# A change to a kernel

A Trainium2 kernel in raw Bass. Each change is traced through the code before it is run; then its result is given, and at the end why.

## The inputs

From the reference program:

~~~python
kernel_name = 'mk_recurrent_d2_jaxref_r8_71ac75'
~~~

The reference program's inputs, by name, type and shape:

~~~text
L0_attn_x: float32 [4, 1024, 128]
L0_attn_W_in: float32 [128, 512]
L0_attn_conv_w: float32 [256, 4]
L0_attn_conv_b: float32 [256]
L0_attn_W_x: float32 [256, 96]
L0_attn_W_dt: float32 [64, 256]
L0_attn_b_dt: float32 [256]
L0_attn_A_log: float32 [256, 16]
L0_attn_D_param: float32 [256]
L0_attn_W_out: float32 [256, 128]
L0_ffn_gate_w: float32 [8, 128]
L0_ffn_w1: float32 [8, 128, 352]
L0_ffn_w2: float32 [8, 352, 128]
L0_ffn_w3: float32 [8, 128, 352]
L0_ffn_sw1: float32 [128, 192]
L0_ffn_sw2: float32 [192, 128]
L0_ffn_sw3: float32 [128, 192]
L1_attn_queries: float32 [4, 32, 128]
L1_attn_combiners: float32 [4, 128, 32]
L1_ffn_gate_w: float32 [8, 128]
L1_ffn_w_gate: float32 [8, 128, 176]
L1_ffn_w_up: float32 [8, 128, 176]
L1_ffn_w_down: float32 [8, 176, 128]
L1_ffn_sw_gate: float32 [128, 176]
L1_ffn_sw_up: float32 [128, 176]
L1_ffn_sw_down: float32 [176, 128]
L1_ffn_shared_gate_w: float32 [1, 128]
~~~

## The kernel

This version passes the check below. Parts that the changes do not touch are left out, as marked.

~~~python
from contextlib import ExitStack
import concourse.bass as bass
from concourse import mybir
F32 = mybir.dt.float32
U32 = mybir.dt.uint32
ALU = mybir.AluOpType
ACT = mybir.ActivationFunctionType
AX = mybir.AxisListType.X
P = 128
NB, L = 4, 1024
CT = L // P
HALF = 512
CH = NB * L // HALF
HT = HALF // P
NS = 16
DI = 256
DK = DI // P
R = 64
NE = 8
TOPK = 2
H0, S0, H1 = 352, 192, 176
HID = {(0, "routed"): H0, (0, "shared"): S0, (1, "routed"): H1, (1, "shared"): H1}
TILES = (TOPK * L + NE * (P - 1)) // P
YROWS = (TILES + CT) * P
GB = 2
NG = NS // GB
EPS = 1e-5
STEPS = CH * NS
def chunks(width):
    return [min(P, width - a) for a in range(0, width, P)]
def make_plan():
    extras = {}
    def at(step, *stage):
        extras.setdefault(step, []).append(stage)
    avail = {}
    def front(l, b, s, per_step):
        at(s, "norm", l, b)
        at(s + 1, "xT", l, b, 0)
        at(s + 1, "xT", l, b, 1)
        at(s + 1, "logits", l, b)
        at(s + 2, "top", l, b)
        at(s + 3, "route", l, b)
        at(s + 3, "rank", l, b)
        at(s + 4, "slots", l, b)
        for i in range(TOPK * CT):
            at(s + 4 + i // per_step, "scatter", l, b, i)
        if l == 1:
            at(s + 3, "gram", b)
            at(s + 4, "mixmat", b)
            at(s + 5, "attn", b, 0)
            at(s + 6, "attn", b, 1)
        avail[l, b, "shared"] = s + 2
        avail[l, b, "routed"] = s + 5 + TOPK * CT // per_step
    def mixer_front(q, s):
        for k in range(DK):
            at(s, "xs", q, k)
        at(s + 1, "conv", q, 0)
        at(s + 2, "conv", q, 1)
        at(s + 3, "xc", q)
        at(s + 4, "dbl", q)
        at(s + 5, "ct", q)
        at(s + 6, "dtr", q)
        at(s + 7, "soft", q)
        at(s + 8, "dt", q)
    for q in range(1, CH):
        mixer_front(q, 16 * (q - 1) + 5)
    for q in range(CH):
        at(16 * q + 13, "z", q, 0)
        at(16 * q + 14, "z", q, 1)
    for b in range(1, NB):
        at(32 * (b - 1) + 1, "xload", b)
        front(0, b, 32 * (b - 1) + 1, 3)
    avail[0, 0, "shared"] = avail[0, 0, "routed"] = 0
    for b in range(NB):
        s = 32 * (b + 1)
        at(s, "fetch", 0, b)
        at(s + 1, "combine", 0, b)
        front(1, b, s + (12 if b < NB - 2 else 2), 3 if b < NB - 1 else 8)
    order = [(l, b, kind, i) for l in range(2) for b in range(NB)
             for kind, count in (("shared", CT), ("routed", TILES)) for i in range(count)]
    todo = {0: [j for j in order if j[0] == 0], 1: [j for j in order if j[0] == 1]}
    lanes = {0: [], 1: []}
    starts = {}
    last = {}
# ... lines 85 to 101 left out
    end = step
    for b in range(NB):
        s0 = 32 * (b + 1) - 8
        assert s0 > last[0, b] + 1
        for i in range(TOPK * CT):
            at(s0 + i // 3, "gather", 0, b, i)
        s1 = max(last[1, b] + 3, 32 * min(b + 3, NB) + 1)
        if s1 > STEPS - 24:
            s1 = max(s1, STEPS + 8 + 4 * b)
        per = 3 if s1 < STEPS else 8
        at(s1, "fetch", 1, b)
        for i in range(TOPK * CT):
            at(s1 + i // per, "gather", 1, b, i)
        at(s1 + 15 // per + 1, "combine", 1, b)
    plan = [("xload", 0), ("norm", 0, 0), ("xT", 0, 0, 0), ("xT", 0, 0, 1), ("xs", 0, 0), ("xs", 0, 1),
            ("logits", 0, 0), ("conv", 0, 0), ("conv", 0, 1), ("top", 0, 0), ("xc", 0), ("dbl", 0), ("ct", 0), ("dtr", 0),
            ("route", 0, 0), ("rank", 0, 0), ("soft", 0), ("slots", 0, 0), ("dt", 0)]
    plan += [("scatter", 0, 0, i) for i in range(TOPK * CT)]
    plan += [("decay", 0)]
    running, waiting = [None, None], [None, None]
    fetched, tiled = [0, 0], [0, 0]
    def slot(lane, new, step):
        cur, out = running[lane], waiting[lane]
        if new is None and cur is None and out is None:
# ... lines 126 to 161 left out
def program(nc, T, out):
    plan, lanes = make_plan()
    use, flip_use = {}, {}
    def takes(*key):
        use[key] = len(use) + 1
    fronts, combos = [], []
    for it in plan:
        if it[0] in ("xT", "logits", "rank", "xs", "dbl", "ct", "z", "mix_out", "gram", "attn"):
            takes(*it)
        elif it[0] == "mixmat":
            takes("pm", it[1])
            takes("wm", it[1])
        elif it[0] == "dtr":
            takes("dtr", it[1], 0)
            takes("dtr", it[1], 1)
        elif it[0] == "flip":
            takes(*it)
            if it[2] is not None:
                flip_use[it[1], it[2]] = len(use)
        if it[0] == "norm":
            fronts.append(it[1:])
        if it[0] == "combine":
            combos.append(it[1:])
    front_no = {f: n + 1 for n, f in enumerate(fronts)}
    combo_no = {f: n for n, f in enumerate(combos)}
    gram_no = {f[1]: n + 1 for n, f in enumerate(f for f in fronts if f[0] == 1)}
    routed_before = {i: [sum(j[2] == "routed" for j in lanes[i][:k]) for k in range(len(lanes[i]) + 1)] for i in lanes}
    ends = {(i, j[:2]): k + 1 for i in lanes for k, j in enumerate(lanes[i])}
    mix_stores = [it for it in plan if it[0] in ("mix_out", "attn")]
# ... lines 191 to 195 left out
    with ExitStack() as ctx:
        def sb(name, shape, dt=F32):
            return ctx.enter_context(nc.sbuf_tensor(name, shape, dt))
        def ps(name, shape):
            return ctx.enter_context(nc.psum_tensor(name, shape, F32))
        def sem(name):
            return ctx.enter_context(nc.semaphore(name))
# ... lines 203 to 210 left out
        w_dt = sb("w_dt", [R, DI])
# ... lines 212 to 214 left out
        bdt = sb("bdt", [P, DK])
# ... lines 216 to 220 left out
        NCONST = 3 * P + NE + NE * CT + TILES + NE
        const = sb("const", [P, NCONST])
        ident, before, ones = (const[:, k * P:(k + 1) * P] for k in range(3))
# ... lines 224 to 240 left out
        top = sb("top", [P, CT, 8])
# ... lines 242 to 253 left out
        wts = [[sb(f"wts{l}{b}", [P, CT, TOPK]) for b in range(NB)] for l in range(2)]
        slots = [[sb(f"slots{l}{b}", [P, CT, TOPK], U32) for b in range(NB)] for l in range(2)]
        expert = [[sb(f"expert{l}{b}", [P, TILES], U32) for b in range(NB)] for l in range(2)]
        sg = sb("sg", [P, NB, CT])
        bd = sb("bd", [P, P])
        pm = sb("pm", [P, P])
        bdw = sb("bdw", [P, P])
        gy = sb("gy", [P, TOPK, CT, P])
        so = sb("so", [P, CT, P])
        sr = sb("sr", [P, CT, P])
        xr = sb("xr", [P, CT, P])
        s_st = sb("s_st", [P, HT, P])
        xs = sb("xs", [P, DK, HALF + 3])
        ca = sb("ca", [P, DK, HALF])
        v = sb("v", [P, DK, HALF])
        dbl = sb("dbl", [R + NS, HALF])
        zs = sb("zs", [P, DK, HALF])
        xc = [sb(f"xc{i}", [P, DK, HALF]) for i in range(2)]
        dt = [sb(f"dt{i}", [P, DK, HALF]) for i in range(2)]
        dtx = [sb(f"dtx{i}", [P, DK, HALF]) for i in range(2)]
        ct = sb("ct", [P, 2, HT, NS])
        bcb = sb("bcb", [P, 2, GB, HALF])
# ... lines 276 to 280 left out
        LW, YR = [H0, H1], 4
# ... lines 282 to 287 left out
        def dram(name, shape):
            return nc.dram_tensor(name, shape, F32, kind="Internal").ap()
        b_rows = [dram(f"b_rows{q}", (NS, HALF)) for q in range(CH)]
# ... lines 291 to 299 left out
        pM = ps("pM", [P, 512])
        bank, tile_bank = [pG, p1], [pU, p1]
        TA = 2 * H1
        YA = 3 * P
        mix_loaded, exp_loaded, zeroed, zero_tile = sem("mix_loaded"), sem("exp_loaded"), sem("zeroed"), sem("zero_tile")
        psum_cleared, scaled, decay_exp, prepared = sem("psum_cleared"), sem("scaled"), sem("decay_exp"), sem("prepared")
        bank_full, bank_read = sem("bank_full"), sem("bank_read")
# ... lines 307 to 312 left out
        halo_ready, conv_ready, thc_ready, xc_ready = sem("halo_ready"), sem("conv_ready"), sem("thc_ready"), sem("xc_ready")
        rows_stored, act_chain, ln_ready, dt_ready, dtx_ready = (
            sem("rows_stored"), sem("act_chain"), sem("ln_ready"), sem("dt_ready"), sem("dtx_ready"))
        b_loaded = [sem("b_loaded0"), sem("b_loaded1")]
        tz_ready, y_ready, accT_full = sem("tz_ready"), sem("y_ready"), sem("accT_full")
        decay_ready, dBx_ready, h_ready, hflip_full, sum_done, carried = (
            sem("decay_ready"), sem("dBx_ready"), sem("h_ready"), sem("hflip_full"), sem("sum_done"), sem("carried"))
        mixed_stored, gathered, fetched, combined, mid_stored, out_stored = (
            sem("mixed_stored"), [sem("gathered0"), sem("gathered1")], sem("fetched"), sem("combined"), sem("mid_stored"),
            sem("out_stored"))
        sum_ready, tg_ready = sem("sum_ready"), sem("tg_ready")
# ... lines 324 to 356 left out
            (w2b[0:48, 0:NE, 1, :], v2[:, 128:176, :].rearrange("e h d -> h e d")),
            (w2b[:, NE, 0, :], T["L1_ffn_sw_down"][0:128, :]), (w2b[0:48, NE, 1, :], T["L1_ffn_sw_down"][128:176, :]),
        ]
        by_tile = "(c p) d -> p c d"
        @block.sync
        def _(sp):
            def b_group(G):
                q, g = divmod(G, NG)
                if G % NG == 0:
                    sp.wait_ge(rows_stored, 16 * (q + 1))
                if G >= 2:
                    sp.wait_ge(dBx_ready, GB * (G - 1))
                src = b_rows[q][g * GB:(g + 1) * GB, :].rearrange("(o n) t -> o n t", o=1)
                sp.dma_start(bcb[:, G % 2, :, :], src.broadcast_to([P, GB, HALF])).then_inc(b_loaded[G % 2], 16)
            for kind, *a in plan:
                if kind == "xload":
                    b, = a
                    if b:
                        sp.wait_ge(xn_ready, front_no[0, b - 1])
                    sp.dma_start(x[:], T["L0_attn_x"][b].rearrange(by_tile, p=P)).then_inc(x_in, 16)
                    if b == 0:
                        for dst, src in mix_loads:
                            sp.dma_start(dst, src).then_inc(mix_loaded, 16)
                        sp.wait_ge(zero_tile, 1)
                        for l in range(2):
                            for i in range(2):
                                rows = rows_in[l][i].rearrange(by_tile, p=P)
                                for c in range(0, TILES, CT):
                                    n = min(CT, TILES - c)
                                    sp.dma_start(rows[:, c:c + n, :], gy[:, 0, 0:n, :]).then_inc(zeroed, 16)
                            if l == 0:
                                for dst, src in exp_loads:
                                    sp.dma_start(dst, src).then_inc(exp_loaded, 16)
                elif kind == "dbl":
                    q, = a
                    sp.wait_ge(bank_read, use["dbl", q])
                    sp.dma_start(b_rows[q], dbl[R:R + NS, :]).then_inc(rows_stored, 16)
                    if q == 0:
                        b_group(0)
                elif kind == "scan":
                    N, = a
                    if N % GB == 0 and N // GB + 1 < CH * NG:
                        b_group(N // GB + 1)
                elif kind == "tile":
                    i, k = a
                    l, b, what, t = lanes[i][k]
                    if what == "routed":
                        m = routed_before[i][k]
                        if m >= 4:
                            sp.wait_ge(tile_full[i], m - 3)
                        sp.wait_ge(scattered[l][b % 2], 16 * TOPK * CT * (b // 2 + 1))
                        sp.dma_start(xg[i][:, m % 4, :], rows_in[l][b % 2][t * P:(t + 1) * P, :]).then_inc(tile_in[i][m % 4], 16)
                elif kind == "flip" and a[2] is not None:
                    i, _, k = a
                    l, b, what, t = lanes[i][k]
                    sp.wait_ge(bank_read, use[(kind, *a)])
                    r = t if what == "routed" else TILES + t
                    sp.dma_start(rows_out[l][b][r * P:(r + 1) * P, :], yj[i][:, k % YR, :]).then_inc(out_rows[i][k % YR], 16)
                elif kind in ("mix_out", "attn"):
                    it = (kind, *a)
                    l, b, m = (0, a[0] // 2, a[0] % 2) if kind == "mix_out" else (1, a[0], a[1])
                    sp.wait_ge(bank_read, use[it])
                    sp.dma_start(mixed[l][b][m * HALF:(m + 1) * HALF, :].rearrange(by_tile, p=P), s_st[:]
                                 ).then_inc(mixed_stored, 16)
                elif kind == "fetch":
                    l, b = a
                    n = combo_no[l, b]
                    if n:
                        pl, pb = combos[n - 1]
                        sp.wait_ge(combined, n)
                        if pl == 0:
                            sp.wait_ge(xn_ready, front_no[1, pb])
# ... lines 429 to 431 left out
                    for i in range(2):
                        if (i, (l, b)) in ends:
                            for r in range(min(YR, ends[i, (l, b)])):
                                sp.wait_ge(out_rows[i][r], 16 * ((ends[i, (l, b)] - r + YR - 1) // YR))
                    sp.dma_start(so[:], rows_out[l][b][TILES * P:, :].rearrange(by_tile, p=P)).then_inc(fetched, 16)
                    src = T["L0_attn_x"][b] if l == 0 else mid[b]
                    sp.dma_start(xr[:], src.rearrange(by_tile, p=P)).then_inc(fetched, 16)
                    final = mix_no[("mix_out", 2 * b + 1) if l == 0 else ("attn", b, 1)]
                    sp.wait_ge(mixed_stored, 16 * (final + 1))
                    sp.dma_start(sr[:], mixed[l][b].rearrange(by_tile, p=P)).then_inc(fetched, 16)
                elif kind == "combine":
                    l, b = a
                    sp.wait_ge(combined, combo_no[l, b] + 1)
                    if l == 0:
                        sp.dma_start(mid[b].rearrange(by_tile, p=P), xr[:]).then_inc(mid_stored, 16)
                    else:
                        sp.dma_start(out[b].rearrange(by_tile, p=P), xr[:]).then_inc(out_stored, 16)
            sp.wait_ge(out_stored, 16 * NB)
        @block.gpsimd
        def _(pool):
            for kind, *a in plan:
                if kind == "norm":
                    F = front_no[tuple(a)]
                    if F == 1:
                        pool.wait_ge(mix_loaded, 16 * len(mix_loads))
                    pool.wait_ge(stats_ready, F)
                    if F > 1:
                        pool.wait_ge(xn_ready, F - 1)
                    pool.tensor_scalar(vpe[:], mv[:, :, 1], EPS, None, ALU.add).then_inc(ve_ready, 1)
                    pool.wait_ge(ve_ready, F)
                    pool.tensor_tensor(rstd[:], vpe[:], mhalf, ALU.pow).then_inc(rstd_ready, 1)
                elif kind == "scatter":
                    l, b, i = a
                    c, k = divmod(i, TOPK)
                    if i == 0:
                        pool.wait_ge(slots_ready, front_no[l, b])
                        if b < 2:
                            pool.wait_ge(zeroed, 16 * 4 * ((TILES + CT - 1) // CT))
                        else:
                            for lane in range(2):
                                if (lane, (l, b - 2)) in ends:
                                    pool.wait_ge(tile_full[lane], routed_before[lane][ends[lane, (l, b - 2)]])
                    pool.indirect_dma_start(rows_in[l][b % 2], bass.IndirectOffsetOnAxis(ap=slots[l][b][:, c, k:k + 1], axis=0),
                                            xn[:, c, :], None).then_inc(scattered[l][b % 2], 16)
                elif kind == "gather":
                    l, b, i = a
                    c, k = divmod(i, TOPK)
                    n = combo_no[l, b]
                    if i == 0:
                        for lane in range(2):
                            if (lane, (l, b)) in ends:
                                for r in range(min(YR, ends[lane, (l, b)])):
                                    pool.wait_ge(out_rows[lane][r], 16 * ((ends[lane, (l, b)] - r + YR - 1) // YR))
                        if n:
                            pool.wait_ge(combined, n)
                    pool.indirect_dma_start(gy[:, k, c, :], None, rows_out[l][b],
                                            bass.IndirectOffsetOnAxis(ap=slots[l][b][:, c, k:k + 1], axis=0)
                                            ).then_inc(gathered[n % 2], 16)
                elif kind == "scan":
                    N, = a
                    q, n = divmod(N, NS)
                    G = N // GB
                    if n == 0:
                        pool.wait_ge(dtx_ready, q + 1)
                    if N % GB == 0:
                        pool.wait_ge(b_loaded[G % 2], 16 * (G // 2 + 1))
                    if N >= 2:
                        pool.wait_ge(h_ready, 2 * (N - 1))
                    row = bcb[:, G % 2, N % GB:N % GB + 1, :].broadcast_to([P, DK, HALF])
                    pool.tensor_tensor(dBx[:, N % 2], dtx[q % 2][:], row, ALU.mult).then_inc(dBx_ready, 1)
        @block.tensor
        def _(pe):
            mm = pe.matmul
            def take(*key):
                if use[key] > 1:
                    pe.wait_ge(bank_read, use[key] - 1)
            expert_reg = [[pe.alloc_register(f"expert{i}{j}") for j in range(4)] for i in range(2)]
            expert_of = [[None] * 4, [None] * 4]
            for kind, *a in plan:
# ... lines 511 to 513 left out
                elif kind == "xT":
                    l, b, m = a
                    pe.wait_ge(xn_ready, front_no[l, b])
                    take(*("xT", *a))
                    for c in range(4):
                        last = pe.transpose(pM[:, c * P:(c + 1) * P], xn[:, 4 * m + c, :], ident)
                    last.then_inc(bank_full, 1)
                elif kind == "logits":
                    l, b = a
                    take("logits", l, b)
                    for c in range(CT):
                        last = mm(pM[:, 16 * c:16 * c + NE + l], xnT[l][b % 2][:, c * P:(c + 1) * P], gate[l][:], start=True, stop=True)
                    last.then_inc(bank_full, 1)
                elif kind == "rank":
                    l, b = a
                    pe.wait_ge(picked_ready, front_no[l, b])
                    take("rank", l, b)
                    flat = picked[:].rearrange("p c e -> p (c e)")
# ... lines 532 to 535 left out
                    for c in range(CT):
                        last = mm(pM[:, CT * NE:(CT + 1) * NE], ones, picked[:, c, :], start=(c == 0), stop=(c == CT - 1))
                    last.then_inc(bank_full, 1)
                elif kind == "gram":
                    take("gram", a[0])
                    for c in range(CT):
                        last = mm(pM[:, 0:P], xn[:, c, :], xn[:, c, :], start=(c == 0), stop=(c == CT - 1))
                    last.then_inc(bank_full, 1)
                elif kind == "mixmat":
                    take("pm", a[0])
                    mm(pM[:, 0:P], bd[:], combi[:], start=True, stop=True).then_inc(bank_full, 1)
                    take("wm", a[0])
                    mm(pM[:, 0:P], queryT[:], pm[:], start=True, stop=True).then_inc(bank_full, 1)
                elif kind == "attn":
                    b, m = a
                    take("attn", b, m)
                    for c in range(4):
                        last = mm(pM[:, c * P:(c + 1) * P], xnT[1][0][:, (4 * m + c) * P:(4 * m + c + 1) * P], bdw[:], start=True, stop=True)
                    last.then_inc(bank_full, 1)
                elif kind in ("xs", "z"):
                    q, k = a
                    take(kind, q, k)
                    w = w_in[:, ((kind == "z") * DK + k) * P:((kind == "z") * DK + k + 1) * P]
                    mm(pM[:], w, xnT[0][q // 2 % 2][:, q % 2 * HALF:(q % 2 + 1) * HALF], start=True, stop=True).then_inc(bank_full, 1)
                elif kind == "dbl":
                    q, = a
                    pe.wait_ge(xc_ready, q + 1)
                    take("dbl", q)
                    for k in range(DK):
                        last = mm(pM[0:R + NS, :], w_x[:, k, 0:R + NS], xc[q % 2][:, k, :], start=(k == 0), stop=(k == DK - 1))
                    last.then_inc(bank_full, 1)
                elif kind == "ct":
                    q, = a
                    take("ct", q)
                    for c in range(HT):
                        for k in range(DK):
                            last = mm(pM[:, c * NS:(c + 1) * NS], xc[q % 2][:, k, c * P:(c + 1) * P], w_x[:, k, R + NS:],
                                      start=(k == 0), stop=(k == DK - 1))
                    last.then_inc(bank_full, 1)
                elif kind == "dtr":
                    q, = a
                    for k in range(DK):
                        take("dtr", q, k)
                        mm(pM[:], w_dt[:, k * P:(k + 1) * P], dbl[0:R, :], start=True, stop=True).then_inc(bank_full, 1)
                elif kind == "hflip":
                    N, = a
                    q, n = divmod(N, NS)
                    pe.wait_ge(h_ready, 2 * (N + 1))
                    if n == 0 and q:
                        pe.wait_ge(y_ready, q)
                    for half in range(2):
                        if N:
                            pe.wait_ge(sum_done, 2 * (N - 1) + half + 1)
                        for c in range(2):
                            for k in range(DK):
# ... lines 591 to 593 left out
                elif kind == "mix_out":
                    q, = a
                    pe.wait_ge(sum_done, 2 * NS * (q + 1))
                    for k in range(DK):
                        for c in range(HT):
                            last = pe.transpose(pH[:, k, c * P:(c + 1) * P], acc[:, c, k * P:(k + 1) * P], ident)
                    last.then_inc(accT_full, 1)
                    pe.wait_ge(y_ready, q + 1)
                    take("mix_out", q)
                    for c in range(HT):
                        for k in range(DK):
                            last = mm(pM[:, c * P:(c + 1) * P], y[:, k, c * P:(c + 1) * P], w_out[:, k, :],
                                      start=(k == 0), stop=(k == DK - 1))
                    last.then_inc(bank_full, 1)
                elif kind == "up":
                    i, k, first, ahead = a
# ... lines 610 to 613 left out
                    def transpose_tile(j):
                        l, b, what, t = lanes[i][j]
                        m = routed_before[i][j]
                        pe.wait_ge(tile_in[i][m % 4], 16 * (m // 4 + 1))
                        pe.transpose(tile_bank[i][:, TA:TA + P], xg[i][:, m % 4, :], ident).then_inc(tile_full[i], 1)
                        pe.wait_ge(slots_ready, front_no[l, b])
                        pe.reg_load(expert_reg[i][j % 4], expert[l][b][0:1, t:t + 1])
                        expert_of[i][j % 4] = pe.snap(expert_reg[i][j % 4], min_val=0, max_val=NE - 1)
# ... lines 622 to 640 left out
                elif kind == "flip":
# ... lines 642 to 648 left out
                    if before_k is not None:
# ... lines 650 to 656 left out
                        for m, wd in enumerate(ks):
                            last = mm(pM[:, YA:YA + P], hT[i][0:wd, m * P:(m + 1) * P], w[0:wd, m, :],
                                      start=(m == 0), stop=(m == len(ks) - 1))
                    last.then_inc(bank_full, 1)
        @block.scalar
        def _(act):
            A = act.activation
            def decay(N):
                q, n = divmod(N, NS)
                if n == 0:
                    act.wait_ge(dt_ready, q + 1)
                for k in range(DK):
                    if N:
                        act.wait_ge(h_ready, 2 * (N - 1) + k + 1)
                    A(pA[:, k, :], dt[q % 2][:, k, :], ACT.Exp, scale=am[:, k, n:n + 1]).then_inc(decay_ready, 1)
            for kind, *a in plan:
                if kind == "xload" and a[0] == 0:
                    act.wait_ge(mix_loaded, 16 * len(mix_loads))
                    A(am[:], am[:], ACT.Exp).then_inc(decay_exp, 1)
                    act.wait_ge(prepared, 1)
                elif kind == "xT":
                    l, b, m = a
                    act.wait_ge(bank_full, use["xT", l, b, m])
                    A(xnT[l][b % 2][:, m * 512:(m + 1) * 512], pM[:], ACT.Copy).then_inc(bank_read, 1)
                elif kind == "logits":
                    l, b = a
                    act.wait_ge(bank_full, use["logits", l, b])
                    if front_no[l, b] > 1:
                        act.wait_ge(zl_ready, front_no[l, b] - 1)
                    A(lg[:, :, 0:NE + l], pM[:, 0:16 * CT].rearrange("p (c e) -> p c e", e=16)[:, :, 0:NE + l], ACT.Copy
                      ).then_inc(bank_read, 1)
                elif kind == "rank":
                    l, b = a
                    act.wait_ge(bank_full, use["rank", l, b])
                    A(rk[:].rearrange("p c e -> p (c e)"), pM[:, 0:(CT + 1) * NE], ACT.Copy).then_inc(bank_read, 1)
                elif kind == "gram":
                    b, = a
                    act.wait_ge(bank_full, use["gram", b])
                    for c in range(4):
                        r = slice(32 * c, 32 * c + 32)
                        last = A(bd[r, r], pM[r, r], ACT.Copy)
                    last.then_inc(bank_read, 1)
                elif kind == "top":
                    l, b = a
                    F = front_no[l, b]
                    act.wait_ge(zl_ready, F)
                    A(el[:], zl[:], ACT.Exp).then_inc(el_ready, 1)
                    if l == 1:
                        A(sg[:, b, :], lg[:, :, NE], ACT.Tanh, scale=0.5).then_inc(sg_ready, 1)
                elif kind == "mixmat":
                    b, = a
                    act.wait_ge(bank_full, use["pm", b])
                    A(pm[:], pM[:, 0:P], ACT.Copy).then_inc(bank_read, 1)
                    act.wait_ge(bank_full, use["wm", b])
                    for c in range(4):
                        r = slice(32 * c, 32 * c + 32)
                        last = A(bdw[r, r], pM[r, r], ACT.Copy)
                    last.then_inc(bank_read, 1)
                elif kind in ("attn", "mix_out"):
                    it = (kind, *a)
                    act.wait_ge(bank_full, use[it])
                    if mix_no[it]:
                        act.wait_ge(mixed_stored, 16 * mix_no[it])
                    A(s_st[:].rearrange("p c d -> p (c d)"), pM[:], ACT.Copy).then_inc(bank_read, 1)
                elif kind == "xs":
                    q, k = a
                    act.wait_ge(halo_ready, q + 1)
                    act.wait_ge(bank_full, use["xs", q, k])
                    A(xs[:, k, 3:3 + HALF], pM[:], ACT.Copy).then_inc(bank_read, 1)
                elif kind == "xc":
                    q, = a
# ... lines 728 to 731 left out
                elif kind == "dbl":
                    q, = a
                    act.wait_ge(bank_full, use["dbl", q])
                    if q:
                        act.wait_ge(rows_stored, 16 * q)
                    A(dbl[:], pM[0:R + NS, :], ACT.Copy).then_inc(bank_read, 1)
                elif kind == "ct":
                    q, = a
                    act.wait_ge(bank_full, use["ct", q])
                    A(ct[:, q % 2, :, :].rearrange("p c n -> p (c n)"), pM[:, 0:HT * NS], ACT.Copy).then_inc(bank_read, 1)
                elif kind == "dtr":
                    q, = a
                    act.wait_ge(xc_ready, q + 1)
                    for k in range(DK):
                        act.wait_ge(bank_full, use["dtr", q, k])
                        A(v[:, k, :], pM[:], ACT.Identity, bias=bdt[:, k:k + 1]).then_inc(bank_read, 1)
                elif kind == "soft":
                    q, = a
                    act.wait_ge(bank_read, use["dtr", q, 1])
                    A(ca[:], v[:], ACT.Abs).then_inc(act_chain, 1)
                    act.wait_ge(act_chain, 2 * q + 1)
                    A(ca[:], ca[:], ACT.Exp, scale=-1.0).then_inc(act_chain, 1)
                    act.wait_ge(act_chain, 2 * q + 2)
                    A(dt[q % 2][:], ca[:], ACT.Ln, bias=1.0).then_inc(ln_ready, 1)
                elif kind == "z":
                    q, k = a
                    act.wait_ge(bank_full, use["z", q, k])
                    if q:
                        act.wait_ge(y_ready, q)
                    A(zs[:, k, :], pM[:], ACT.Tanh, scale=0.5).then_inc(tz_ready, 1)
                elif kind == "decay":
                    act.wait_ge(prepared, 2)
                    decay(0)
                elif kind == "scan":
                    N, = a
                    q, n = divmod(N, NS)
                    if N + 1 < STEPS:
                        decay(N + 1)
                    if q % 2 == 0:
                        act.wait_ge(h_ready, 2 * N + 2)
                        A(carry[:, :, n], h[:, N % 2, :, HALF - 1], ACT.Copy).then_inc(carried, 1)
                elif kind == "up":
                    i, k, first, ahead = a
                    l, b, what, t = lanes[i][k]
                    hid = HID[l, what]
                    def copy_tile(j):
                        act.wait_ge(tile_full[i], routed_before[i][j] + 1)
                        A(xgT[i][:], tile_bank[i][:, TA:TA + P], ACT.Copy).then_inc(tile_copied[i], 1)
# ... lines 780 to 789 left out
                elif kind == "flip":
                    i, k, before_k = a
                    act.wait_ge(bank_full, use[("flip", *a)])
                    if before_k is not None:
                        if before_k >= YR:
                            act.wait_ge(out_rows[i][before_k % YR], 16 * (before_k // YR))
                        last = A(yj[i][:, before_k % YR, :], pM[:, YA:YA + P], ACT.Copy)
                    if k is not None:
                        w = P * len(chunks(HID[lanes[i][k][0], lanes[i][k][2]]))
                        last = A(hT[i][:, 0:w], pM[:, 0:w], ACT.Copy)
                    last.then_inc(bank_read, 1)
                elif kind == "combine":
                    l, b = a
                    n = combo_no[l, b]
                    act.wait_ge(sum_ready, n + 1)
                    A(gy[:, 1], gy[:, 0], ACT.Tanh, scale=0.5).then_inc(tg_ready, 1)
        @block.vector
        def _(dve):
            cnt = [0]
            def link(ins):
                cnt[0] += 1
                ins.then_inc(dve_chain, 1)
                dve.wait_ge(dve_chain, cnt[0])
            def per_token(ap, n):
                return ap.rearrange("p (c o) -> p c o", o=1).broadcast_to([P, CT, n])
            dve.memset(gy[:, 0], 0.0).then_inc(zero_tile, 1)
            for t in (pA, pH, pG, pU, p1, pM):
                dve.memset(t[:], 0.0)
# ... lines 818 to 826 left out
            for kind, *a in plan:
                if kind == "norm":
                    l, b = a
                    F = front_no[l, b]
# ... lines 831 to 851 left out
                elif kind == "route":
                    l, b = a
                    F = front_no[l, b]
# ... lines 855 to 938 left out
                elif kind == "scan":
                    N, = a
# ... lines 941 to 951 left out
                elif kind == "sum":
                    N, = a
# ... lines 954 to 972 left out
                elif kind == "mix_out":
# ... lines 974 to 978 left out
                    link(last)
                    dve.wait_ge(bank_read, use["z", q, 1])
                    dve.scalar_tensor_tensor(out=y[:], in0=y[:], scalar=0.5, in1=zs[:], op0=ALU.mult, op1=ALU.mult).then_inc(y_ready, 1)
                elif kind == "tile":
# ... lines 983 to 987 left out
                elif kind == "gate":
# ... lines 989 to 993 left out
                    if k >= 2:
                        dve.wait_ge(bank_full, flip_use[i, k - 2])
                    dve.scalar_tensor_tensor(out=hj[i][:, k % 2, 0:hid], in0=tj[i][:, 0:hid], scalar=1.0, in1=bank[i][:, 0:hid],
                                             op0=ALU.add, op1=ALU.mult).then_inc(a_ready[i], 1)
                    dve.wait_ge(a_ready[i], k + 1)
                    if 2 * hid > 512:
                        dve.wait_ge(gu_full[i], k + 1)
                        if k in tile_ahead:
                            dve.wait_ge(tile_copied[i], tile_ahead[k])
                    dve.tensor_tensor(hj[i][:, k % 2, 0:hid], hj[i][:, k % 2, 0:hid], up, ALU.mult).then_inc(hj_ready[i], 1)
                elif kind == "combine":
                    l, b = a
                    n = combo_no[l, b]
                    dve.wait_ge(gathered[n % 2], 16 * TOPK * CT * (n // 2 + 1))
                    dve.wait_ge(fetched, 48 * (n + 1))
                    for k in range(TOPK):
                        last = dve.tensor_tensor(gy[:, k], gy[:, k], wts[l][b][:, :, k:k + 1].broadcast_to([P, CT, P]), ALU.mult)
                    link(last)
                    if l == 1:
                        link(dve.tensor_tensor(so[:], so[:], per_token(sg[:, b, :], P), ALU.mult))
                    link(dve.tensor_tensor(gy[:, 0], gy[:, 0], gy[:, 1], ALU.add))
                    dve.tensor_tensor(gy[:, 0], gy[:, 0], so[:], ALU.add).then_inc(sum_ready, 1)
                    dve.wait_ge(tg_ready, n + 1)
                    link(dve.scalar_tensor_tensor(out=gy[:, 0], in0=gy[:, 1], scalar=1.0, in1=gy[:, 0], op0=ALU.add, op1=ALU.mult))
                    link(dve.tensor_tensor(gy[:, 0], gy[:, 0], sr[:], ALU.mult))
                    dve.scalar_tensor_tensor(out=xr[:], in0=gy[:, 0], scalar=0.5, in1=xr[:], op0=ALU.mult, op1=ALU.add).then_inc(combined, 1)
                    dve.wait_ge(combined, n + 1)
def kernel(**inputs):
    import numpy as np
    import concourse.bacc as bacc
    from concourse.bass_utils import run_bass_kernel_spmd
    def half(a):
        return np.ascontiguousarray(np.asarray(a).reshape(DK, P).T)
    nc = bacc.Bacc("TRN2", target_bir_lowering=False, num_devices=1)
    arrays = {n: np.ascontiguousarray(inputs[n]) for n in (
        "L0_attn_x", "L0_attn_W_in", "L0_attn_conv_w", "L0_attn_W_x", "L0_attn_W_dt", "L0_attn_A_log", "L0_attn_W_out",
        "L0_ffn_w1", "L0_ffn_w2", "L0_ffn_w3", "L0_ffn_sw1", "L0_ffn_sw2", "L0_ffn_sw3", "L1_ffn_w_gate", "L1_ffn_w_up",
        "L1_ffn_w_down", "L1_ffn_sw_gate", "L1_ffn_sw_up", "L1_ffn_sw_down")}
    arrays["conv_b"], arrays["b_dt"], arrays["D_param"] = (half(inputs["L0_attn_" + n]) for n in ("conv_b", "b_dt", "D_param"))
    arrays["gate0T"] = np.ascontiguousarray(np.asarray(inputs["L0_ffn_gate_w"]).T)
    arrays["gate1T"] = np.ascontiguousarray(
        np.concatenate([np.asarray(inputs["L1_ffn_gate_w"]), np.asarray(inputs["L1_ffn_shared_gate_w"])]).T)
    arrays["combi"] = np.ascontiguousarray(np.asarray(inputs["L1_attn_combiners"]).transpose(1, 0, 2).reshape(P, P))
    arrays["queryT"] = np.ascontiguousarray(np.asarray(inputs["L1_attn_queries"]).transpose(2, 0, 1).reshape(P, P))
    row = np.ones((P, 1), np.float32)
    arrays["const"] = np.ascontiguousarray(np.concatenate([
        np.eye(P), np.triu(np.ones((P, P)), 1), np.ones((P, P)), row * np.arange(NE), row * np.tile(P * np.arange(CT), NE),
        row * np.arange(TILES), row * np.full(NE, -0.5)], axis=1).astype(np.float32))
    T = {n: nc.dram_tensor(f"in_{n}", a.shape, mybir.dt.from_np(a.dtype), kind="ExternalInput").ap() for n, a in arrays.items()}
    out = nc.dram_tensor("out_0", (NB, L, P), F32, kind="ExternalOutput").ap()
    program(nc, T, out)
    r = run_bass_kernel_spmd(nc, [{f"in_{n}": a for n, a in arrays.items()}], core_ids=[0])
    return r.results[0]["out_0"]
~~~

## The check

Each version is built for the chip and then run in the instruction-level simulator with its race detector on. The run must end, and the outputs must be finite and agree with the reference within bounds. A version can fail by a data race, a semaphore race, a deadlock, NaN or inf, wrong values, a read of memory that it has not written, or a refusal by the build. The simulator fills memory that was never written with NaN and refuses most reads of bytes that still belong to an earlier tile. The race detector takes semaphore waits and drains, with what follows from them, as order. Queue order serves between TensorE's matmuls and transposes, except in the row-tile case below; on another engine it does not order a compute instruction's write after an earlier compute instruction's read, whatever the distance. It also counts as data races, when nothing orders them, two engines on one PSUM bank and 32-partition quadrant, reads included; two matmuls from different row tiles of one tiling mode into one bank and quadrant; and two Pool instructions in which different Q7 cores both read or both write the same 16 partitions, the cores being counted from each operand's start partition. A wait on an engine's compute instruction covers its earlier compute instructions. Most reads of SBUF or PSUM bytes last written under another tensor's name are refused, padding included.

## Change 1, to the kernel above

~~~diff
--- before.py
+++ after.py
@@ -36,46 +36,49 @@
     def front(l, b, s, per_step):
         at(s, "norm", l, b)
         at(s + 1, "xT", l, b, 0)
-        at(s + 1, "xT", l, b, 1)
-        at(s + 1, "logits", l, b)
-        at(s + 2, "top", l, b)
-        at(s + 3, "route", l, b)
-        at(s + 3, "rank", l, b)
-        at(s + 4, "slots", l, b)
+        at(s + 2, "xT", l, b, 1)
+        at(s + 3, "logits", l, b)
+        at(s + 4, "top", l, b)
+        at(s + 5, "route", l, b)
+        at(s + 5, "rank", l, b)
+        at(s + 6, "slots", l, b)
         for i in range(TOPK * CT):
-            at(s + 4 + i // per_step, "scatter", l, b, i)
+            at(s + 6 + i // per_step, "scatter", l, b, i)
         if l == 1:
-            at(s + 3, "gram", b)
-            at(s + 4, "mixmat", b)
-            at(s + 5, "attn", b, 0)
-            at(s + 6, "attn", b, 1)
-        avail[l, b, "shared"] = s + 2
-        avail[l, b, "routed"] = s + 5 + TOPK * CT // per_step
+            at(s + 1, "gram", b)
+            at(s + 2, "pm", b)
+            at(s + 3, "wm", b)
+            at(s + 4, "attn", b, 0)
+            at(s + 5, "attn", b, 1)
+        avail[l, b, "shared"] = s + 3
+        avail[l, b, "routed"] = s + 7 + TOPK * CT // per_step
     def mixer_front(q, s):
-        for k in range(DK):
-            at(s, "xs", q, k)
-        at(s + 1, "conv", q, 0)
-        at(s + 2, "conv", q, 1)
-        at(s + 3, "xc", q)
-        at(s + 4, "dbl", q)
-        at(s + 5, "ct", q)
-        at(s + 6, "dtr", q)
-        at(s + 7, "soft", q)
-        at(s + 8, "dt", q)
+        at(s, "xs", q, 0)
+        at(s + 1, "xs", q, 1)
+        at(s + 2, "conv", q, 0)
+        at(s + 3, "conv", q, 1)
+        at(s + 4, "xc", q)
+        at(s + 5, "dbl", q)
+        at(s + 6, "ct", q)
+        at(s + 6, "dtr", q, 0)
+        at(s + 7, "dtr", q, 1)
+        at(s + 8, "soft", q)
+        at(s + 9, "dt", q)
     for q in range(1, CH):
         mixer_front(q, 16 * (q - 1) + 5)
     for q in range(CH):
-        at(16 * q + 13, "z", q, 0)
-        at(16 * q + 14, "z", q, 1)
+        at(16 * q + 2, "z", q, 0)
+        at(16 * q + 4, "z", q, 1)
     for b in range(1, NB):
-        at(32 * (b - 1) + 1, "xload", b)
+        at(max(0, 32 * (b - 1) - 6), "xload", b)
         front(0, b, 32 * (b - 1) + 1, 3)
     avail[0, 0, "shared"] = avail[0, 0, "routed"] = 0
     for b in range(NB):
         s = 32 * (b + 1)
         at(s, "fetch", 0, b)
-        at(s + 1, "combine", 0, b)
-        front(1, b, s + (12 if b < NB - 2 else 2), 3 if b < NB - 1 else 8)
+        for part in range(3):
+            at(s + 1 + part, "combine", 0, b, part)
+        front(1, b, s + (13 if b < NB - 2 else 4), 3 if b < NB - 1 else 8)
     order = [(l, b, kind, i) for l in range(2) for b in range(NB)
              for kind, count in (("shared", CT), ("routed", TILES)) for i in range(count)]
     todo = {0: [j for j in order if j[0] == 0], 1: [j for j in order if j[0] == 1]}
@@ -112,9 +115,10 @@
         at(s1, "fetch", 1, b)
         for i in range(TOPK * CT):
             at(s1 + i // per, "gather", 1, b, i)
-        at(s1 + 15 // per + 1, "combine", 1, b)
+        for part in range(3):
+            at(s1 + 15 // per + 1 + part, "combine", 1, b, part)
     plan = [("xload", 0), ("norm", 0, 0), ("xT", 0, 0, 0), ("xT", 0, 0, 1), ("xs", 0, 0), ("xs", 0, 1),
-            ("logits", 0, 0), ("conv", 0, 0), ("conv", 0, 1), ("top", 0, 0), ("xc", 0), ("dbl", 0), ("ct", 0), ("dtr", 0),
+            ("logits", 0, 0), ("conv", 0, 0), ("conv", 0, 1), ("top", 0, 0), ("xc", 0), ("dbl", 0), ("ct", 0), ("dtr", 0, 0), ("dtr", 0, 1),
             ("route", 0, 0), ("rank", 0, 0), ("soft", 0), ("slots", 0, 0), ("dt", 0)]
     plan += [("scatter", 0, 0, i) for i in range(TOPK * CT)]
     plan += [("decay", 0)]
@@ -166,22 +170,16 @@
         use[key] = len(use) + 1
     fronts, combos = [], []
     for it in plan:
-        if it[0] in ("xT", "logits", "rank", "xs", "dbl", "ct", "z", "mix_out", "gram", "attn"):
+        if it[0] in ("xT", "logits", "rank", "xs", "dbl", "ct", "dtr", "z", "mix_out", "gram", "pm", "wm", "attn"):
             takes(*it)
-        elif it[0] == "mixmat":
-            takes("pm", it[1])
-            takes("wm", it[1])
-        elif it[0] == "dtr":
-            takes("dtr", it[1], 0)
-            takes("dtr", it[1], 1)
         elif it[0] == "flip":
             takes(*it)
             if it[2] is not None:
                 flip_use[it[1], it[2]] = len(use)
         if it[0] == "norm":
             fronts.append(it[1:])
-        if it[0] == "combine":
-            combos.append(it[1:])
+        if it[0] == "combine" and it[3] == 0:
+            combos.append(it[1:3])
     front_no = {f: n + 1 for n, f in enumerate(fronts)}
     combo_no = {f: n for n, f in enumerate(combos)}
     gram_no = {f[1]: n + 1 for n, f in enumerate(f for f in fronts if f[0] == 1)}
@@ -360,14 +358,6 @@
         by_tile = "(c p) d -> p c d"
         @block.sync
         def _(sp):
-            def b_group(G):
-                q, g = divmod(G, NG)
-                if G % NG == 0:
-                    sp.wait_ge(rows_stored, 16 * (q + 1))
-                if G >= 2:
-                    sp.wait_ge(dBx_ready, GB * (G - 1))
-                src = b_rows[q][g * GB:(g + 1) * GB, :].rearrange("(o n) t -> o n t", o=1)
-                sp.dma_start(bcb[:, G % 2, :, :], src.broadcast_to([P, GB, HALF])).then_inc(b_loaded[G % 2], 16)
             for kind, *a in plan:
                 if kind == "xload":
                     b, = a
@@ -391,12 +381,6 @@
                     q, = a
                     sp.wait_ge(bank_read, use["dbl", q])
                     sp.dma_start(b_rows[q], dbl[R:R + NS, :]).then_inc(rows_stored, 16)
-                    if q == 0:
-                        b_group(0)
-                elif kind == "scan":
-                    N, = a
-                    if N % GB == 0 and N // GB + 1 < CH * NG:
-                        b_group(N // GB + 1)
                 elif kind == "tile":
                     i, k = a
                     l, b, what, t = lanes[i][k]
@@ -439,8 +423,8 @@
                     final = mix_no[("mix_out", 2 * b + 1) if l == 0 else ("attn", b, 1)]
                     sp.wait_ge(mixed_stored, 16 * (final + 1))
                     sp.dma_start(sr[:], mixed[l][b].rearrange(by_tile, p=P)).then_inc(fetched, 16)
-                elif kind == "combine":
-                    l, b = a
+                elif kind == "combine" and a[2] == 2:
+                    l, b = a[:2]
                     sp.wait_ge(combined, combo_no[l, b] + 1)
                     if l == 0:
                         sp.dma_start(mid[b].rearrange(by_tile, p=P), xr[:]).then_inc(mid_stored, 16)
@@ -541,9 +525,10 @@
                     for c in range(CT):
                         last = mm(pM[:, 0:P], xn[:, c, :], xn[:, c, :], start=(c == 0), stop=(c == CT - 1))
                     last.then_inc(bank_full, 1)
-                elif kind == "mixmat":
+                elif kind == "pm":
                     take("pm", a[0])
                     mm(pM[:, 0:P], bd[:], combi[:], start=True, stop=True).then_inc(bank_full, 1)
+                elif kind == "wm":
                     take("wm", a[0])
                     mm(pM[:, 0:P], queryT[:], pm[:], start=True, stop=True).then_inc(bank_full, 1)
                 elif kind == "attn":
@@ -573,10 +558,11 @@
                                       start=(k == 0), stop=(k == DK - 1))
                     last.then_inc(bank_full, 1)
                 elif kind == "dtr":
-                    q, = a
-                    for k in range(DK):
-                        take("dtr", q, k)
-                        mm(pM[:], w_dt[:, k * P:(k + 1) * P], dbl[0:R, :], start=True, stop=True).then_inc(bank_full, 1)
+                    q, k = a
+                    if k == 0:
+                        pe.wait_ge(bank_read, use["dbl", q])
+                    take("dtr", q, k)
+                    mm(pM[:], w_dt[:, k * P:(k + 1) * P], dbl[0:R, :], start=True, stop=True).then_inc(bank_full, 1)
                 elif kind == "hflip":
                     N, = a
                     q, n = divmod(N, NS)
@@ -669,6 +655,14 @@
                     if N:
                         act.wait_ge(h_ready, 2 * (N - 1) + k + 1)
                     A(pA[:, k, :], dt[q % 2][:, k, :], ACT.Exp, scale=am[:, k, n:n + 1]).then_inc(decay_ready, 1)
+            def b_group(G):
+                q, g = divmod(G, NG)
+                if g == 0:
+                    act.wait_ge(rows_stored, 16 * (q + 1))
+                if G >= 2:
+                    act.wait_ge(dBx_ready, GB * (G - 1))
+                src = b_rows[q][g * GB:(g + 1) * GB, :].rearrange("(o n) t -> o n t", o=1)
+                act.dma_start(bcb[:, G % 2, :, :], src.broadcast_to([P, GB, HALF])).then_inc(b_loaded[G % 2], 16)
             for kind, *a in plan:
                 if kind == "xload" and a[0] == 0:
                     act.wait_ge(mix_loaded, 16 * len(mix_loads))
@@ -703,10 +697,12 @@
                     A(el[:], zl[:], ACT.Exp).then_inc(el_ready, 1)
                     if l == 1:
                         A(sg[:, b, :], lg[:, :, NE], ACT.Tanh, scale=0.5).then_inc(sg_ready, 1)
-                elif kind == "mixmat":
+                elif kind == "pm":
                     b, = a
                     act.wait_ge(bank_full, use["pm", b])
                     A(pm[:], pM[:, 0:P], ACT.Copy).then_inc(bank_read, 1)
+                elif kind == "wm":
+                    b, = a
                     act.wait_ge(bank_full, use["wm", b])
                     for c in range(4):
                         r = slice(32 * c, 32 * c + 32)
@@ -740,11 +736,11 @@
                     act.wait_ge(bank_full, use["ct", q])
                     A(ct[:, q % 2, :, :].rearrange("p c n -> p (c n)"), pM[:, 0:HT * NS], ACT.Copy).then_inc(bank_read, 1)
                 elif kind == "dtr":
-                    q, = a
-                    act.wait_ge(xc_ready, q + 1)
-                    for k in range(DK):
-                        act.wait_ge(bank_full, use["dtr", q, k])
-                        A(v[:, k, :], pM[:], ACT.Identity, bias=bdt[:, k:k + 1]).then_inc(bank_read, 1)
+                    q, k = a
+                    if k == 0:
+                        act.wait_ge(xc_ready, q + 1)
+                    act.wait_ge(bank_full, use["dtr", q, k])
+                    A(v[:, k, :], pM[:], ACT.Identity, bias=bdt[:, k:k + 1]).then_inc(bank_read, 1)
                 elif kind == "soft":
                     q, = a
                     act.wait_ge(bank_read, use["dtr", q, 1])
@@ -760,6 +756,7 @@
                         act.wait_ge(y_ready, q)
                     A(zs[:, k, :], pM[:], ACT.Tanh, scale=0.5).then_inc(tz_ready, 1)
                 elif kind == "decay":
+                    b_group(0)
                     act.wait_ge(prepared, 2)
                     decay(0)
                 elif kind == "scan":
@@ -767,6 +764,8 @@
                     q, n = divmod(N, NS)
                     if N + 1 < STEPS:
                         decay(N + 1)
+                    if N % GB == 0 and N // GB + 1 < CH * NG:
+                        b_group(N // GB + 1)
                     if q % 2 == 0:
                         act.wait_ge(h_ready, 2 * N + 2)
                         A(carry[:, :, n], h[:, N % 2, :, HALF - 1], ACT.Copy).then_inc(carried, 1)
@@ -798,8 +797,8 @@
                         w = P * len(chunks(HID[lanes[i][k][0], lanes[i][k][2]]))
                         last = A(hT[i][:, 0:w], pM[:, 0:w], ACT.Copy)
                     last.then_inc(bank_read, 1)
-                elif kind == "combine":
-                    l, b = a
+                elif kind == "combine" and a[2] == 1:
+                    l, b = a[:2]
                     n = combo_no[l, b]
                     act.wait_ge(sum_ready, n + 1)
                     A(gy[:, 1], gy[:, 0], ACT.Tanh, scale=0.5).then_inc(tg_ready, 1)
@@ -1002,22 +1001,26 @@
                             dve.wait_ge(tile_copied[i], tile_ahead[k])
                     dve.tensor_tensor(hj[i][:, k % 2, 0:hid], hj[i][:, k % 2, 0:hid], up, ALU.mult).then_inc(hj_ready[i], 1)
                 elif kind == "combine":
-                    l, b = a
+                    l, b, part = a
                     n = combo_no[l, b]
-                    dve.wait_ge(gathered[n % 2], 16 * TOPK * CT * (n // 2 + 1))
-                    dve.wait_ge(fetched, 48 * (n + 1))
-                    for k in range(TOPK):
-                        last = dve.tensor_tensor(gy[:, k], gy[:, k], wts[l][b][:, :, k:k + 1].broadcast_to([P, CT, P]), ALU.mult)
-                    link(last)
-                    if l == 1:
-                        link(dve.tensor_tensor(so[:], so[:], per_token(sg[:, b, :], P), ALU.mult))
-                    link(dve.tensor_tensor(gy[:, 0], gy[:, 0], gy[:, 1], ALU.add))
-                    dve.tensor_tensor(gy[:, 0], gy[:, 0], so[:], ALU.add).then_inc(sum_ready, 1)
-                    dve.wait_ge(tg_ready, n + 1)
-                    link(dve.scalar_tensor_tensor(out=gy[:, 0], in0=gy[:, 1], scalar=1.0, in1=gy[:, 0], op0=ALU.add, op1=ALU.mult))
-                    link(dve.tensor_tensor(gy[:, 0], gy[:, 0], sr[:], ALU.mult))
-                    dve.scalar_tensor_tensor(out=xr[:], in0=gy[:, 0], scalar=0.5, in1=xr[:], op0=ALU.mult, op1=ALU.add).then_inc(combined, 1)
-                    dve.wait_ge(combined, n + 1)
+                    if part == 0:
+                        dve.wait_ge(gathered[n % 2], 16 * TOPK * CT * (n // 2 + 1))
+                        for k in range(TOPK):
+                            last = dve.tensor_tensor(gy[:, k], gy[:, k], wts[l][b][:, :, k:k + 1].broadcast_to([P, CT, P]), ALU.mult)
+                        link(last)
+                        link(dve.tensor_tensor(gy[:, 0], gy[:, 0], gy[:, 1], ALU.add))
+                    elif part == 1:
+                        dve.wait_ge(fetched, 48 * (n + 1))
+                        if l == 1:
+                            link(dve.tensor_tensor(so[:], so[:], per_token(sg[:, b, :], P), ALU.mult))
+                        dve.tensor_tensor(gy[:, 0], gy[:, 0], so[:], ALU.add).then_inc(sum_ready, 1)
+                    else:
+                        dve.wait_ge(tg_ready, n + 1)
+                        link(dve.scalar_tensor_tensor(out=gy[:, 0], in0=gy[:, 1], scalar=1.0, in1=gy[:, 0], op0=ALU.add, op1=ALU.mult))
+                        link(dve.tensor_tensor(gy[:, 0], gy[:, 0], sr[:], ALU.mult))
+                        dve.scalar_tensor_tensor(out=xr[:], in0=gy[:, 0], scalar=0.5, in1=xr[:], op0=ALU.mult, op1=ALU.add
+                                                 ).then_inc(combined, 1)
+                        dve.wait_ge(combined, n + 1)
 def kernel(**inputs):
     import numpy as np
     import concourse.bacc as bacc
~~~

### Trace

1. Hunks in order:
- `front`: xT half 1, logits, top, route, rank, slots and scatter are shifted. gram moves to s+1, mixmat is split into pm and wm, and `avail` is later.
- `mixer_front`: xs and dtr are split by k. z moves to 16q+2 and 16q+4. xload is earlier.
- combine becomes three parts at successive steps, and front(1,b) starts at s+13 or s+4.
- `takes`/`combos` bookkeeping uses the new tuples.
- SP loses `b_group` and ACT gains it (bcb, b_loaded, rows_stored, dBx_ready).
- PE, ACT and DVE branches are split (pM, gy, so, xr, gathered, fetched, combined).
Parts of make_plan and `slot` are left out.

2. pM bookkeeping. Can splitting pm/wm and dtr misnumber the bank? `takes(*it)` gives ("pm", b), ("wm", b) and ("dtr", q, k) one number each in plan order. PE uses `take("wm", a[0])`, and ACT waits `bank_full` at the same key. wm reads `pm[:]`. Its take waits bank_read >= use[wm]-1, which is at least use[pm]. The same argument gives bd to pm and bdw to attn. Each bank use still has one producer and one reader increment, so the numbering holds.

3. dtr. PE with k=0 waits `bank_read, use["dbl", q]`. k=1 is later on the same queue, so dbl is written for both. ACT writes `v` after `xc_ready` q+1, waited at k=0 and inherited by k=1. The next `A(dbl[:]...)` waits bank_full of dbl q+1, issued by PE after both dtr matmuls, and matmuls complete in program order. That protects dbl. soft waits for use["dtr", q, 1].

4. gram before xT half 1. Both read xn, and xT half 0, placed first at s+1, has `pe.wait_ge(xn_ready, front_no[l, b])`. An overwrite of xn by a later norm follows scatters at s+6 to s+11. Fronts at 33, 45, 65, 77, 100 and 132 give scatter ends 44, 56, 76, 88, 111 and 139, each before the next norm. The norm's own waits are left out. xT half 1 precedes logits on PE, and the zl/picked chain follows logits.

5. z. ACT waits `y_ready, q` before rewriting zs. For q=1, z now stands at step 18. `hflip` with n == 0 waits y_ready q, so mix_out(0) must be planned before hflip(16). The hflip placement is left out, but step 18 appears to be after it. mix_out(q) waits for z(q,1) at 16q+4, well before mix_out(q) near 16q+16.

6. bcb on ACT. At scan N (even), G = N/2+1 and the wait is dBx_ready >= 2(G-1) = N. For G=2 (N=2) the wait is 2: scans 0 and 1 finished reading slot 0. For N=62, G=32 and q=4: rows_stored >= 80, with dbl(4) at step 48+10=58. The last is N=126: `64 < CH*NG` is 64 < 64, so none is issued. Just before, decay(N+1) waits h_ready 2N, which already implies dBx of N-1. Each b_loaded semaphore has one DMA in flight, because slot G-2 was consumed first. Group 0 is issued at the decay stage, after the SP stage of dbl(0). An ACT-issued DMA is HWDGE and legal. This closes.

7. xload. b=1 at step 0, b=2 at 26, b=3 at 58. SP waits xn_ready of norm(0,b-1), planned at prologue, 1 and 33. All are earlier, so x is free.

8. combine, local order. Part 0 links the two products and the sum of gy. Part 1 waits fetched, and when l == 1 links so. ACT tanh follows sum_ready, and part 2 waits tg_ready. SP stores at part 2 after combined n+1. Moving the so product after the first add changes no value. gathered and fetched are each waited before the first use. norm(1,b) reads xr after part 2: s+4 against s+3.

9. combine, waits by other engines across the three steps. With NB=4, STEPS=128. combine(0,2) has s=96, so the parts stand at 97, 98 and 99. For layer 1, b=0, `s1 = max(last[1, b] + 3, 32 * min(b + 3, NB) + 1)` is max(last+3, 97). For b>=1 the floor 129 exceeds 104 and moves them to 140, 144 and 148. What is waited for at step 97? combos are (0,0), (0,1), (0,2), (1,0), so combo_no[1,0]=3.

10. Pool at gather(1,0,0), if s1=97: `if n: pool.wait_ge(combined, n)` needs combined >= 3. The third increment of combined is part 2 of combine(0,2), which DVE reaches at step 99. Pool's scan(98) comes after this gather in its queue. DVE at scan(98) needs dBx(98) from Pool, since h is built from decay and dBx. The DVE queue holds scan(98) before the step-99 part 2. So Pool waits for DVE part 2, DVE waits for dBx(98), and dBx(98) is behind Pool's wait: a cycle. Before the change combine(0,2) stood whole at step 97, appended in the earlier loop and hence ahead of the gather, so the wait could be met.

11. Does it hold for other s1? With s1=98, Pool waits before scan(99) and part 2 is still at 99: the outcome turns on where extras stand against the scan in a step, which is left out. With s1=99 or later, part 2 precedes the gather and the wait closes. So last[1,0] decides, and its computation is in the omitted lines 85 to 101. Known bounds: avail[1,0,"shared"]=48, avail[1,0,"routed"]=45+7+5=57, 31 jobs. s1=97 needs last <= 94, that is 23 routed jobs in about 37 steps. Layer 0 b=0 must do 31 jobs by step 22 (`assert s0 > last[0, b] + 1`, s0=24), a rate above one per step. At anything near that rate last[1,0] is around 80, giving s1=97.

12. SP at the same place: fetch(1,0) has pl=0, so it waits `xn_ready, front_no[1, 2]`, norm at step 100, where it was 98. SP is held over steps 97 to 100 with its tile loads and row stores behind it. xg and yj are four deep, so this is a second possible cycle, depending on the lead in `slot`. Removing b_group from SP takes the scan off this path, but not the gather on Pool.

13. Other combine pairs: gather(0,1) at 56 waits combined 1 (parts at 33-35). gather(0,2) at 88 waits 2 (65-67). gather(0,3) at 120 waits 4: combine(1,0) at 103-105. gather(1,1) at 140 waits 5 (129-131). gather(1,2) at 144 waits 6, and combine(1,1) with per=8 is at 142, 143 and 144. Its part 2 at 144 is appended in the earlier b iteration, ahead of the gather. gather(1,3) at 148 waits for part 2 at 148, likewise ahead. These hold.

14. Weighing: the bank numbering holds and bcb accesses close on printed waits; xn rests also on the norm's own waits, which are left out. The one open fault is Pool's `combined` wait at step 97 against part 2 at step 99. It is certain on every schedule if last[1,0] <= 94, which the visible rates make likely though the lines that fix it are unseen. No race comes earlier. Forecast: the run stops in a deadlock.

Verdict before the run: it deadlocks (chance of passing: 32 in 100).

### Result

The version deadlocked.

~~~text
DeadlockException: Deadlock detected!
simulate(): machine quiescent with 7 timeline(s) still parked — deadlock:
  Core 0: PL waits for DVE, DVE waits for PL.
  Core 0: PL is stuck at I-2048 (RegisterMove, just before kernel.py:471): combined (Sem149) is 2 and must be >= 3. DVE I-19364 (TensorScalarPtr, kernel.py:1021) would add 1, but comes 36 instructions after I-19307, where DVE is stuck; 5 more instructions would add to it.
  Core 0: DVE is stuck at I-19307 (EventSemaphore, just before kernel.py:949): dBx_ready (Sem140) is 98 and must be >= 99. PL I-2058 (TensorTensor, kernel.py:485) would add 1, but comes 7 instructions after I-2048, where PL is stuck; 29 more instructions would add to it.
  Core 0: ACT is stuck at I-15007 (Activation, kernel.py:657): h_ready (Sem141) is 196 and must be >= 197. DVE I-19309 (TensorScalarPtr, kernel.py:949) would add 1, but comes 2 instructions after I-19307, where DVE is stuck; 59 more instructions would add to it.
  Core 0: PE is stuck at I-10137 (EventSemaphore, just before kernel.py:624): hj_ready0 (Sem173) is 128 and must be >= 129. DVE I-19316 (TensorTensor, kernel.py:1002) would add 1, but comes 6 instructions after I-19307, where DVE is stuck; 37 more instructions would add to it.
  Core 0: SP is stuck at I-924 (EventSemaphore, just before kernel.py:420): combined (Sem149) is 2 and must be >= 3. DVE I-19364 (TensorScalarPtr, kernel.py:1021) would add 1, but comes 36 instructions after I-19307, where DVE is stuck; 5 more instructions would add to it.
~~~

## Trying a fix

Steps 9 to 12 found this fault. PL stands at `combined` 2 of 3, the first wait of gather(1,0,0); DVE stands at `dBx_ready` 98 of 99, needed by scan(98), ahead of combine(0,2) part 2 at step 99. SP waits for the same 3, and next for norm(1,2) at step 100. The floor of `s1` must therefore move to 100.

~~~diff
--- before.py
+++ after.py
@@ -109,5 +109,5 @@
         for i in range(TOPK * CT):
             at(s0 + i // 3, "gather", 0, b, i)
-        s1 = max(last[1, b] + 3, 32 * min(b + 3, NB) + 1)
+        s1 = max(last[1, b] + 3, 32 * min(b + 3, NB) + 4)
         if s1 > STEPS - 24:
             s1 = max(s1, STEPS + 8 + 4 * b)
~~~

With the floor at 100, combine(0,2) part 2 at step 99 and norm(1,2), appended to step 100 in an earlier loop, both precede fetch(1,0) and its gathers. The later batches keep their floors of 140, 144 and 148. combine(1,0) then takes steps 106 to 108, before gather(0,3) at 120. The remaining risk is a fault in the part of the run after step 98, such as the tail, which the deadlock hid. Chance of passing: 85 in 100.

The patched version passed the check.

The run confirms that the plan completes with the floor at 100 (simulator only, not run on a chip). The patch cures the fault and gives up two or three steps of early start for `fetch(1,0)` and its gathers. "must therefore move to 100" is unproven: 99 already puts part 2 ahead of the gather, though `fetch(1,0)` would then still stand ahead of norm(1,2) at step 100, and whether that blocks turns on left-out lines. "the first wait of gather(1,0,0)" is false: waits on `out_rows` precede it. Another place for a fix is the spread of `combine(0,2)` over three steps.

## Why change 1 failed

The deciding rule is that a wait must not stand, in its engine's queue, ahead of work that its increment depends on; it comes from the code's plan order and the message. Before the change the whole `combine(0,2)` stood at step 97, appended before the gather, so the wait could be met. A chip would likely hang as well, since the waits are in the program (not run).

The trace in hindsight. The forecast was right. Step 10 decided it; step 11 rested on left-out lines for `last[1,0]` and estimated a start of 97. The result confirms a start early enough to block, but not whether it was 97 or 98. Step 11 leaves 98 open without need: if a step's extras stand together, before or after its scan, the gather at 98 precedes a scan on Pool that DVE needs before part 2 at 99, so that start deadlocks too. Steps 9 and 13 take 140, 144 and 148 as exact, but `last[1, b] + 3` can exceed them; they are lower bounds. Step 6 is false in "decay(N+1) waits h_ready 2N": the waits are 2N + 1 and 2N + 2, which imply `dBx` of N as well as of N-1. Step 12 has fetch held by `xn_ready`; SP stopped first at `combined` >= 3. In the patched version fetch stands at step 100, behind part 2 at 99 and behind the norm appended earlier to step 100, so this second hold is gone too.

To carry over. When one planned stage is split over later steps, recompute for every engine that waits on its last increment whether that wait now precedes, in its own queue, work that the incrementing engine still needs.
